# A change to a kernel

A Trainium2 kernel in raw Bass. Each change is traced through the code before it is run; then its result is given, and at the end why.

## The inputs

The reference program's inputs, by name, type and shape:

~~~text
x: float32 [16, 128, 128]
ctx_1024: float32 [16, 77, 128]
condB_pt: float32 [16]
condB_tau: float32 [16]
fside_BxS2_0: float32 [16, 77]
_lenS2: int32 [16]
L0_xcond_W_a: float32 [128, 128]
L0_xcond_W_c: float32 [128, 256]
L0_ffn_W1: float32 [8, 128, 512]
L0_ffn_b1: float32 [8, 512]
L0_ffn_W2: float32 [8, 512, 128]
L0_ffn_b2: float32 [8, 128]
L0_ffn_Wr: float32 [128, 8]
L0_ffn_br: float32 [8]
L0_ffn_gamma: float32 [128]
L0_ffn_beta: float32 [128]
L1_xcond_Wq: float32 [128, 128]
L1_xcond_bq: float32 [128]
L1_xcond_Wk: float32 [128, 128]
L1_xcond_bk: float32 [128]
L1_xcond_Wv: float32 [128, 128]
L1_xcond_bv: float32 [128]
L1_xcond_Wo: float32 [128, 128]
L1_xcond_bo: float32 [128]
L1_ffn_weight: float32 [128, 128]
L1_ffn_bias: float32 [128]
L2_xcond_Wq: float32 [128, 128]
L2_xcond_bq: float32 [128]
L2_xcond_Wk: float32 [128, 128]
L2_xcond_bk: float32 [128]
L2_xcond_Wv: float32 [128, 128]
L2_xcond_bv: float32 [128]
L2_xcond_Wo: float32 [128, 128]
L2_xcond_bo: float32 [128]
L2_ffn_W1: float32 [8, 128, 256]
L2_ffn_b1: float32 [8, 256]
L2_ffn_W3: float32 [8, 128, 256]
L2_ffn_b3: float32 [8, 256]
L2_ffn_W2: float32 [8, 256, 128]
L2_ffn_b2: float32 [8, 128]
L2_ffn_Wg: float32 [128, 8]
L2_ffn_bg: float32 [8]
L2_ffn_Wf: float32 [128, 128]
L2_ffn_bf: float32 [128]
L3_xcond_Wq: float32 [128, 128]
L3_xcond_bq: float32 [128]
L3_xcond_Wk: float32 [128, 128]
L3_xcond_bk: float32 [128]
L3_xcond_Wv: float32 [128, 128]
L3_xcond_bv: float32 [128]
L3_xcond_Wo: float32 [128, 128]
L3_xcond_bo: float32 [128]
L3_ffn_Wr: float32 [128, 4]
L3_ffn_br: float32 [4]
L3_ffn_We1: float32 [4, 128, 512]
L3_ffn_be1: float32 [4, 512]
L3_ffn_We2: float32 [4, 512, 128]
L3_ffn_be2: float32 [4, 128]
~~~

## The kernel

This version passes the check below. Parts that the changes do not touch are left out, as marked.

~~~python
from contextlib import ExitStack
import concourse.bass as bass
from concourse import mybir
F32 = mybir.dt.float32
BF16 = mybir.dt.bfloat16
I32 = mybir.dt.int32
U32 = mybir.dt.uint32
ACT = mybir.ActivationFunctionType
ALU = mybir.AluOpType
AX = mybir.AxisListType.X
NB = 16
T = 128
D = 128
# ... lines 14 to 16 left out
G = 4
NG = NB // G
Q4 = 4
F0 = 512
C0 = F0 // 128
# ... lines 22 to 26 left out
ROW_COUNTS = (("delta", NB), ("L0_ffn_b2", 8), ("L2_ffn_b2", 8), ("L3_ffn_be2", 4), ("L0_ffn_br", 1),
# ... lines 28 to 31 left out
ROW = {name: sum(n for _, n in ROW_COUNTS[:i]) for i, (name, _) in enumerate(ROW_COUNTS)}
NROWS = sum(n for _, n in ROW_COUNTS)
# ... lines 34 to 39 stand in the diff
        self.base, self.count, self.loop = 0, 0, None
    def link(self, instruction):
        self.count += 1
        instruction.then_inc(self.semaphore, 1)
        self.engine.wait_ge(self.semaphore, self.base + self.count)
# ... lines 45 to 52 left out
        self.base, self.count = self.loop[0] + (t - lo) * per_step, 0
    def leave(self, hi):
        start, lo, per_step = self.loop
        assert self.count == per_step, self.count
        self.base, self.count, self.loop = start + (hi - lo) * per_step, 0, None
def after(engine, semaphore, value):
    if not isinstance(value, int) or value > 0:
        engine.wait_ge(semaphore, value)
# ... lines 61 to 70 left out
def spread(ap, axis, n):
    shape = list(ap.shape)
    return ap.unsqueeze(axis).broadcast_to(shape[:axis] + [n] + shape[axis:])
# ... lines 74 to 82 left out
        def _(pool):
            numbers = sorted(PHASE_SEMAPHORES)
            while numbers:
                n = 1
                while n < len(numbers) and numbers[n] == numbers[0] + n:
                    n += 1
                pool.sem_clear(range(numbers[0], numbers[0] + n))
                del numbers[:n]
    PHASE_SEMAPHORES.clear()
class Fp6:
    def __init__(self, sb, name, blocks):
        wide, narrow = [128, blocks, MX_BLOCK], [128, blocks]
        self.x = sb(name, wide)
        self.step, self.near, self.off = sb(name + "_step", wide), sb(name + "_near", wide), sb(name + "_off", wide)
        self.scale, self.inverse = sb(name + "_scale", narrow), sb(name + "_inverse", narrow)
# ... lines 98 to 119 left out
def allocate(nc, ctx):
    r = Resident()
    def sb(name, shape, dt=F32):
        return ctx.enter_context(nc.sbuf_tensor(name, shape, dt))
# ... lines 124 to 126 left out
    r.ident = sb("ident", [128, 128])
    r.ones128 = sb("ones128", [16, 128])
    r.ones3 = sb("ones3", [128, 128], BF16)
    r.bias3 = sb("bias3", [128, NROWS, 128], BF16)
    r.head_mask = sb("head_mask", [D, H])
    r.tau = sb("tau", [128, NB])
    r.hid_cols = sb("hid_cols", [128, NCOLS])
    r.half_exp = sb("half_exp", [128, 8])
    r.eps = sb("eps", [128, 8])
    r.iota8 = sb("iota8", [128, 8])
    r.turned = {}
    for L in (1, 2, 3):
# ... lines 139 to 155 left out
    r.L3_We2 = sb("L3_We2", [128, 4, C0, D])
    r.L3_Wr = sb("L3_Wr", [D, 4])
    r.gamma = sb("gamma", [128, D])
# ... lines 159 to 165 stand in the diff
    r.banks = ctx.enter_context(nc.psum_tensor("banks", [128, 8, 512], F32))
    r.bank = [r.banks[:, i, :] for i in range(8)]
# ... lines 168 to 170 left out
def setup(nc, r, a, masks, raw):
    with ExitStack() as ctx:
        def sb(name, shape, dt=F32):
            return ctx.enter_context(nc.sbuf_tensor(name, shape, dt))
        def sem(name):
            return signal(ctx, nc.semaphore(name))
# ... lines 177 to 191 left out
            def _(sp):
                sp.dma_start(r.ctx_rows[:, :, :], a["ctx_1024"].rearrange("b s d -> s b d")).then_inc(ctx_loaded, 16)
                sp.dma_start(wa_nat[:, :], a["L0_xcond_W_a"]).then_inc(wc_loaded, 16)
                sp.dma_start(wc_nat[:, :], a["L0_xcond_W_c"]).then_inc(wc_loaded, 16)
                for n, (c0, cn) in COL.items():
                    sp.dma_start(colstack[c0:c0 + cn, :], a[n].rearrange("e (c p) -> (e c) p", p=128)).then_inc(col_loaded, 16)
                sp.dma_start(r.x[:, :, :], a["x"].rearrange("b t d -> t b d")).then_inc(x_loaded, 16)
                sp.wait_ge(x_loaded, 16)
# ... lines 200 to 266 left out
class Norm:
    def __init__(self, nc, ctx, name, n, r, buffers=1):
        self.nc, self.n, self.r, self.buffers = nc, n, r, buffers
        self.stats = ctx.enter_context(nc.sbuf_tensor(name + "_stats", [128, buffers, n, 6], F32))
        self.moments = ctx.enter_context(nc.sbuf_tensor(name + "_moments", [128, buffers, n, 2], F32))
# ... lines 272 to 275 left out
        self.rstd_ready = signal(ctx, nc.semaphore(name + "_rstd_ready"))
    def take_moments(self, order, p, tiles):
        for k, x in enumerate(tiles):
            ins = self.nc.vector.bn_stats(self.stats[:, p, k, :], x)
        order.settle(ins)
        for k in range(self.n):
            ins = self.nc.vector.bn_aggr(self.moments[:, p, k, :], self.stats[:, p, k, :])
        ins.then_inc(self.moments_ready, 1)
    def take_rstd(self, pool, p, i):
# ... lines 285 to 287 left out
        self.nc.gpsimd.tensor_tensor(self.rstd[:, p, :], self.var_eps[:, p, :], self.r.half_exp[:, 0:self.n], ALU.pow).then_inc(self.rstd_ready, 1)
    def apply(self, p, outs, tiles):
        for k, (o, x) in enumerate(zip(outs, tiles)):
            ins = self.nc.vector.tensor_scalar(o, x, self.moments[:, p, k, 0:1], self.rstd[:, p, k:k + 1], ALU.subtract, ALU.mult)
        return ins
class Masks:
    def __init__(self, nc, ctx):
        def sb(name, shape, dt=F32):
            return ctx.enter_context(nc.sbuf_tensor("mask_" + name, shape, dt))
        self.keep, self.neg, self.gauss = sb("keep", [128, NB, S]), sb("neg", [128, NB, S]), sb("gauss", [128, NB, S])
        self.idx_i, self.idx = sb("idx_i", [128, S], I32), sb("idx", [128, S])
        self.start, self.end, self.len_f = sb("start", [128, NB]), sb("end", [128, NB]), sb("len_f", [128, NB])
        self.p_t, self.len_i = sb("p_t", [128, NB]), sb("len_i", [128, NB], I32)
class Raw:
    def __init__(self, nc, ctx):
        def sb(name, shape, dt=F32):
            return ctx.enter_context(nc.sbuf_tensor("raw_" + name, shape, dt))
        self.qkv = sb("qkv", [D, 9, D])
        self.wo = sb("wo", [D, 3, D])
        self.wo_perm = sb("wo_perm", [D, 3, 4, 4, DH])
        self.rows = sb("rows", [NROWS, 128])
        self.rest = [sb(f"rest{k}", [NROWS, 128]) for k in range(2)]
# ... lines 310 to 381 stand in the diff
            return ctx.enter_context(nc.sbuf_tensor("wa_" + name, shape, dt))
        def two(name, shape):
            return [sb(f"{name}{p}", shape) for p in range(2)]
        def sem(name):
            return signal(ctx, nc.semaphore("wa_" + name))
        norm = Norm(nc, ctx, "wa_norm", G, r, buffers=2)
        xn, xnT = sb("xn", [T, G, D]), two("xnT", [D, G, T])
        keys = two("keys", [D, G, S])
        probs, pT = two("probs", [T, G, S]), sb("pT", [S, G, T])
        mx, total, rtotal = sb("mx", [T, G]), sb("total", [T, G]), sb("rtotal", [T, G])
        context, upd = sb("context", [D, G, T]), sb("upd", [T, G, D])
        order_s = sem("dve_order")
        xn_ready, front_psum, keys_ready, scores_psum = sem("xn_ready"), sem("front_psum"), sem("keys_ready"), sem("scores_psum")
# ... lines 395 to 399 left out
        b_xnT, b_keys, b_scores, b_pT, b_context = r.bank[0:5]
        b_out = r.bank[5:7]
# ... lines 402 to 404 left out
        def tiles(n):
            return slice(n * G, n * G + G)
        with nc.Block() as block:
# ... lines 408 to 443 left out
            def _(pool):
                g_ = nc.gpsimd
                order = Chain(g_, pool_order_s)
                for n in range(NG):
                    norm.take_rstd(pool, n % 2, n)
                    if n == 1:
                        nc.gpsimd.memset(r.bias3[:, :, :].rearrange("p n w -> p (n w)").bitcast(U32), 0)
                        pool.wait_ge(rows_loaded, 16 * len(ROW_COUNTS))
                        parts, rest = raw.parts, raw.rest
# ... lines 453 to 456 left out
                        g_.tensor_copy(parts[:, 2, :], rest[1][:, :]).then_inc(parts_made, 1)
                pool.wait_ge(w_loaded, 16 * 12)
                for L in range(3):
                    g_.tensor_copy(raw.wo_perm[:, L, :, :, :], raw.wo[:, L, :].rearrange("p (g j e) -> p j g e", g=4, j=4))
                link = order.link
                link(g_.memset(r.earlier[:, :], 1.0))
                g_.affine_select(out=r.earlier[:, :], in_=r.earlier[:, :], compare_op=ALU.is_gt, fill=0.0, base=0,
# ... lines 464 to 472 stand in the diff
            def _(dve):
                order = Chain(nc.vector, order_s, sem("settled"))
                link, v = order.link, nc.vector
                for t in STEPS:
                    n = t + 1
                    if group(n):
                        dve.wait_ge(norm.rstd_ready, n + 1)
                        after(dve, front_psum, n)
                        norm.apply(n % 2, [xn[:, k, :] for k in range(G)], [r.x[:, n * G + k, :] for k in range(G)]).then_inc(xn_ready, 1)
                    n = t
                    if group(n):
# ... lines 484 to 490 left out
                        v.tensor_tensor(p[:, :, :], p[:, :, :], spread(mx[:, :], 2, S), ALU.subtract).then_inc(shifted, 1)
# ... lines 492 to 538 left out
            def _(pe):
                m = nc.tensor
                for t in STEPS:
# ... lines 542 to 569 left out
                    if group(n):
                        pe.wait_ge(xn_ready, n + 1)
# ... lines 572 to 574 left out
                        m.matmul(b_keys[:, 0:G * S], r.WaT[:, :], r.ctx_cols[:, tiles(n), :], start=True, stop=True).then_inc(front_psum, 1)
                    n = t - 1
                    if group(n):
                        pe.wait_ge(context_ready, n + 1)
                        for k in range(G):
# ... lines 580 to 586 stand in the diff
        def several(n, name, shape):
            return [sb(f"{name}{p}", shape) for p in range(n)]
        def sem(name):
            return signal(ctx, nc.semaphore(f"at{L}_" + name))
        Wq, Wk, Wv, Wo = (r.turned[f"{n}{L}"] for n in ("Wq", "Wk", "Wv", "Wo"))
        norm = Norm(nc, ctx, f"at{L}_norm", G, r, buffers=2)
        kT, v_nat, tau_bq = sb("kT", [D, NB, S]), sb("v_nat", [S, NB, D]), sb("tau_bq", [D, NB])
        xn, xnT, qT = several(2, "xn", [T, D]), several(2, "xnT", [D, T]), several(2, "qT", [D, T])
# ... lines 595 to 598 left out
        mx, total, rtotal = sb("mx", [T, H]), sb("total", [T, H]), several(2, "rtotal", [T, H])
# ... lines 600 to 606 left out
        xn_ready, front_psum, front_taken = sem("xn_ready"), sem("front_psum"), sem("front_taken")
# ... lines 608 to 616 left out
        def bias(row):
            return r.bias3[:, ROW[f"L{L}_xcond_{row}"], :]
# ... lines 619 to 624 stand in the diff
                for p in range(2):
# ... lines 626 to 628 left out
                for t in STEPS:
                    n = t - 1
                    if valid(n):
                        pool.wait_ge(rtotal_ready, n + 1)
                        e = exps[n % EB]
                        p_.tensor_tensor(e[:, :, :], e[:, :, :], spread(rtotal[n % 2][:, :], 2, S), ALU.mult).then_inc(probs_ready, 1)
                    n = t + 3
                    if valid(n):
                        pool.wait_ge(kT_ready, 1)
                        after(pool, scores_psum, n - 1)
                        p_.tensor_tensor(k_wide[n % 2][:, :, :], spread(kT[:, n, :], 1, Q4), spread(r.mask4[:, :], 2, S),
                                         ALU.mult).then_inc(k_wide_ready, 1)
# ... lines 641 to 656 left out
            def _(dve):
                v = nc.vector
                order = Chain(nc.vector, order_s, sem("settled"))
                def moments(i):
                    after(dve, xn_ready, 4 * (i - 1))
                    norm.take_moments(order, i % 2, [r.x[:, n, :] for n in range(i * G, i * G + G)])
# ... lines 663 to 823 left out
        def sb(name, shape, dt=F32):
            return ctx.enter_context(nc.sbuf_tensor("rf_" + name, shape, dt))
        def two(name, shape):
            return [sb(f"{name}{p}", shape) for p in range(2)]
        def sem(name):
            return signal(ctx, nc.semaphore("rf_" + name))
        E, K = 8, 2
        xn = sb("xn_all", [T, NB, D])
        w1 = two("w1_", [D, K, F0])
        norm = Norm(nc, ctx, "rf_norm", G, r, buffers=NG)
        means, mean_of = sb("means", [D, NB]), sb("mean_of", [T, 1])
        logits, p_all, best, which = sb("logits", [NB, E]), sb("p_all", [NB, E]), sb("best", [NB, E]), sb("which", [NB, E], U32)
# ... lines 836 to 839 left out
        expert = sb("expert", [128, NB, K], I32)
        onehot, picked = sb("onehot", [128, NB * K, E]), sb("picked", [128, NB * K, C0, E])
        b1 = sb("b1", [128, NB * K, C0])
        xc, xnT = two("xc", [T, D]), two("xnT", [D, T])
        hidden = [[sb(f"hidden{p}{k}", [128, C0, T]) for k in range(K)] for p in range(2)]
        y, part = two("y", [T, D]), sb("part", [T, D])
        norm2 = Norm(nc, ctx, "rf_norm2", 1, r, buffers=2)
        order_s, order2_s = sem("dve_order"), sem("dve_order2")
        xn_all_ready, means_psum, means_ready, logits_psum = sem("xn_all_ready"), sem("means_psum"), sem("means_ready"), sem("logits_psum")
# ... lines 849 to 851 left out
        xc_ready, xnT_psum, xnT_ready = sem("xc_ready"), sem("xnT_psum"), sem("xnT_ready")
        hidden_psum, hidden_ready, out_psum, y_ready, x_done = sem("hidden_psum"), sem("hidden_ready"), sem("out_psum"), sem("y_ready"), sem("x_done")
        z_ready = sem("z_ready")
        b_small, b_xnT, b_out = r.bank[0], r.bank[0], (r.bank[5], r.bank[6])
# ... lines 856 to 890 left out
                def moments(i):
                    norm.take_moments(order, i, [r.x[:, n, :] for n in range(i * G, i * G + G)])
# ... lines 893 to 1048 left out
        def sb(name, shape, dt=F32):
            return ctx.enter_context(nc.sbuf_tensor("ql_" + name, shape, dt))
        def sem(name):
            return signal(ctx, nc.semaphore("ql_" + name))
        NBL = D // MX_BLOCK
        norm = Norm(nc, ctx, "ql_norm", G, r, buffers=2)
# ... lines 1055 to 1115 left out
            def _(act):
                s = nc.scalar
                act.wait_ge(wdT_psum, 1)
                s.activation(wdT[:, :], b_wd[:, 0:D], ACT.Copy).then_inc(wdT_ready, 1)
                for n in range(NG):
                    act.wait_ge(xdT_psum, n + 1)
                    after(act, y_psum, n)
                    s.activation(xdT[:, :, :], b_xdT[:, :], ACT.Copy).then_inc(xdT_ready, 1)
# ... lines 1124 to 1139 left out
def gated_ffn(nc, r):
    with ExitStack() as ctx:
        def sb(name, shape, dt=F32):
            return ctx.enter_context(nc.sbuf_tensor("gf_" + name, shape, dt))
        def two(name, shape):
            return [sb(f"{name}{p}", shape) for p in range(2)]
        def sem(name):
            return signal(ctx, nc.semaphore("gf_" + name))
        E, C = 8, 2
        U = E * C
        norm = Norm(nc, ctx, "gf_norm", G, r)
        xn, xnT = sb("xn", [T, G, D]), sb("xnT", [D, G, T])
        logits, p_all, mx, total, rtotal = sb("logits", [T, G, E]), sb("p_all", [T, G, E]), sb("mx", [T, G]), sb("total", [T, G]), sb("rtotal", [T, G])
        best, which, which_f = sb("best", [T, G, E]), sb("which", [T, G, E], U32), sb("which_f", [T, G, 2])
        hit, gate = [sb(f"hit{k}", [T, G, E]) for k in range(2)], sb("gate", [T, G, E])
# ... lines 1155 to 1158 left out
        xn_ready, xnT_psum, xnT_ready, logits_psum, shifted, exps_ready = sem("xn_ready"), sem("xnT_psum"), sem("xnT_ready"), sem("logits_psum"), sem("shifted"), sem("exps_ready")
        h13_psum, h3_ready, u_ready, hidden_ready = sem("h13_psum"), sem("h3_ready"), sem("u_ready"), sem("hidden_ready")
        out_psum, mixed_in, mixedT_psum, mixedT_ready, y_psum, x_done = sem("out_psum"), sem("mixed_in"), sem("mixedT_psum"), sem("mixedT_ready"), sem("y_psum"), sem("x_done")
        b_h1, b_h3, b_out = r.bank[0:2], r.bank[2:4], r.bank[4:6]
        b_xnT, b_small = r.bank[6], r.bank[7]
        c1, _ = COL["L2_ffn_b1"]
        c3, _ = COL["L2_ffn_b3"]
        with nc.Block() as block:
            @block.gpsimd
            def _(pool):
                with pool.Fori(0, NG, 1) as g:
                    norm.take_rstd(pool, 0, g)
# ... lines 1171 to 1298 left out
            def _(pe):
                m = nc.tensor
                tokens = xnT[:, :, :].rearrange("p g t -> p (g t)")
                def turn_xn(g):
                    pe.wait_ge(xn_ready, g + 1)
                    after(pe, mixedT_ready, g - 1)
                    for k in range(G):
                        last = m.transpose(b_xnT[:, T * k:T * k + T], xn[:, k, :], r.ident[:, :])
                    last.then_inc(xnT_psum, 1)
                def logit(g):
                    pe.wait_ge(xnT_ready, g + 1)
                    after(pe, shifted, g)
                    for k in range(G):
                        last = m.matmul(b_small[:, E * k:E * k + E], xnT[:, k, :], r.L2_Wg[:, :], start=True, stop=True)
                    last.then_inc(logits_psum, 1)
# ... lines 1314 to 1361 left out
                group(NG - 1, last=True)
                turn_mixed(NG - 1)
                final(NG - 1)
def switch_ffn(nc, r, out):
# ... lines 1366 to 1431 stand in the diff
            def _(dve):
# ... lines 1433 to 1504 stand in the diff
                m = nc.tensor
# ... lines 1506 to 1533 stand in the diff
                        after(pe, hidden_ready, s)
                        for c in range(C):
                            last = m.matmul(b_h[(s + 1) % 2][:, T * c:T * c + T], w1[(s + 1) % 2][:, 128 * c:128 * c + 128], rowsT[(s + 1) % 2][:, :],
                                            start=True, stop=True)
                        last.then_inc(h_psum, 1)
                    n = s + 2
# ... lines 1540 to 1548 stand in the diff
                        for c in range(C):
                            last = m.matmul(b_out[s % 2][:, 0:D], hidden[s % 2][:, c, :], r.L3_We2[:, chosen, c, :], start=False, stop=(c == C - 1))
                        last.then_inc(out_psum, 1)
def build(nc, a, out):
    with ExitStack() as ctx:
# ... lines 1554 to 1559 left out
                window_attention(nc, r, masks, raw, a)
            routed_ffn(nc, r, raw)
# ... lines 1562 to 1568 stand in the diff
_INS = ['x', 'ctx_1024', 'condB_pt', 'condB_tau', 'fside_BxS2_0', '_lenS2', 'L0_xcond_W_a', 'L0_xcond_W_c',
        'L0_ffn_W1', 'L0_ffn_b1', 'L0_ffn_W2', 'L0_ffn_b2', 'L0_ffn_Wr', 'L0_ffn_br', 'L0_ffn_gamma', 'L0_ffn_beta',
# ... lines 1571 to 1591 left out
~~~

## The check

Each version is built for the chip and then run in the instruction-level simulator with its race detector on. The run must end, and the outputs must be finite and agree with the reference within bounds. A version can fail by a data race, a semaphore race, a deadlock, NaN or inf, wrong values, a read of memory that it has not written, or a refusal by the build. The simulator fills memory that was never written with NaN and refuses most reads of bytes that still belong to an earlier tile. The race detector takes semaphore waits and drains, with what follows from them, as order. Queue order serves between TensorE's matmuls and transposes, except in the row-tile case below; on another engine it does not order a compute instruction's write after an earlier compute instruction's read, whatever the distance. It also counts as data races, when nothing orders them, two engines on one PSUM bank and 32-partition quadrant, reads included; two matmuls from different row tiles of one tiling mode into one bank and quadrant; and two Pool instructions in which different Q7 cores both read or both write the same 16 partitions, the cores being counted from each operand's start partition. A wait on an engine's compute instruction covers its earlier compute instructions. Most reads of SBUF or PSUM bytes last written under another tensor's name are refused, padding included.

## Change 1, to the kernel above

~~~diff
--- before.py
+++ after.py
@@ -34,6 +34,8 @@
 COL = {"L0_ffn_b1": (0, 32), "L2_ffn_b1": (32, 16), "L2_ffn_b3": (48, 16), "L3_ffn_be1": (64, 16)}
 NCOLS = 80
 FFN0_LOADS, BIG_LOADS = 9, 7
+SF_WIDTH, SF_ROWS = 2 * 128 + 1, 9 * 1024
+BLANK = 1.0e6
 class Chain:
     def __init__(self, engine, semaphore, settled=None):
         self.engine, self.semaphore, self.settled = engine, semaphore, settled
@@ -159,7 +161,9 @@
     r.beta = sb("beta", [128, D])
     r.mask4 = sb("mask4", [D, 4])
     r.earlier, r.iota128 = sb("earlier", [128, 128], BF16), sb("iota128", [128, 128])
-    r.lane, r.code, r.tile_rows = sb("lane", [128, 1]), sb("code", [128, 2 * NB]), sb("tile_rows", [128, NB])
+    r.lane = sb("lane", [128, 1])
+    r.blank = sb("blank", [128, SF_WIDTH])
+    r.sf_scratch = nc.dram_tensor("sf_scratch", (SF_ROWS, SF_WIDTH), F32, kind="Internal").ap()
     r.count_i = sb("count_i", [128, 128], I32)
     r.ones_rows = sb("ones_rows", [128, 128], BF16)
     r.delta3 = sb("delta3", [128, NB, S], BF16)
@@ -310,72 +314,68 @@
         self.parts = sb("parts", [NROWS, 3, 128], BF16)
         self.bias_dram = nc.dram_tensor("bias_parts", (3, NROWS, 128), BF16, kind="Internal").ap()
 class Dispatch:
-    def __init__(self, nc, ctx, name, r, E, K, slots):
-        self.nc, self.r, self.E, self.K, self.slots = nc, r, E, K, slots
+    def __init__(self, nc, ctx, name, r, scratch, E, K, width, block):
+        self.nc, self.r, self.scratch, self.E, self.K, self.width, self.block = nc, r, scratch, E, K, width, block
+        self.slots = slots = (NB * T * K + E * (block - 1)) // block
+        self.parts = NB * T // block
         def sb(n, shape, dt=F32):
             return ctx.enter_context(nc.sbuf_tensor(f"{name}_{n}", shape, dt))
-        A = NB * K
-        self.hit = sb("hit", [T, K, NB, E])
-        self.taken = sb("taken", [T, NB + 1, E], BF16)
-        self.over, self.tiles = sb("over", [T, E, NB]), sb("tiles", [T, E])
-        self.run, self.start = sb("run", [T, 2, E + 4]), sb("start", [T, E])
-        self.where, self.places = sb("where", [T, NB, E]), sb("places", [T, K, NB, E])
-        self.pos, self.pos_i = sb("pos", [T, A]), sb("pos_i", [T, A], I32)
-        self.slot_i, self.slot, self.row = sb("slot_i", [T, A], I32), sb("slot", [T, A]), sb("row", [T, A])
-        self.row_hot = sb("row_hot", [T, A, 128], BF16)
-        self.slot_hot, self.value = sb("slot_hot", [T, A, slots], BF16), sb("value", [T, A, 2, slots], BF16)
-        self.later, self.expert_f, self.expert = sb("later", [T, slots, E]), sb("expert_f", [T, slots]), sb("expert", [T, slots], I32)
-        self.token, self.empty = sb("token", [128, slots]), sb("empty", [128, slots])
-        self.source, self.target = sb("source", [128, slots], I32), sb("target", [128, slots], I32)
-    def clear(self, v):
-        v.memset(self.taken[:, NB:NB + 1, :], 0.0)
-        return v.memset(self.run[:, :, :], 0.0)
-    def count(self, m, b_rank):
-        E = self.E
-        out = b_rank[:, 0:(NB + 1) * E].rearrange("p (b e) -> p b e", e=E)
-        m.matmul(out, self.r.earlier[:, :], self.taken[:, :, :], start=True, stop=False, skip_group_check=True)
+        self.rows = sb("rows", [T, NB, width])
+        self.hit, self.taken = sb("hit", [T, K, NB, E]), sb("taken", [T, NB, E], BF16)
+        self.where, self.places = sb("where", [T, G, E]), sb("places", [T, K, G, E])
+        self.pos, self.pos_i = sb("pos", [T, K, NB]), sb("pos_i", [T, K, NB], I32)
+        self.base, self.limits, self.first = sb("base", [T, E]), sb("limits", [T, self.parts]), sb("first", [T, slots])
+        self.over, self.parts_of = sb("over", [T, E, self.parts]), sb("parts_of", [T, E])
+        self.run, self.start, self.jump = sb("run", [T, 2, 2 * E]), sb("start", [T, E]), sb("jump", [T, E])
+        self.later, self.jumps = sb("later", [T, slots, E - 1]), sb("jumps", [T, slots, E - 1])
+        self.expert_f, self.expert = sb("expert_f", [T, slots]), sb("expert", [T, slots], I32)
+        self.offset_f, self.offset = sb("offset_f", [T, slots]), sb("offset", [T, slots], I32)
+    def constants(self, v):
+        line = self.r.iota128
+        v.memset(self.run[:, :, :], 0.0)
+        v.tensor_scalar(self.base[:, :], line[:, 0:self.E], float(NB * T), None, ALU.mult)
+        v.tensor_scalar(self.limits[:, :], line[:, 0:self.parts], float(self.block), None, ALU.mult)
+        return v.tensor_scalar(self.first[:, :], line[:, 0:self.slots], float(self.block), None, ALU.mult)
+    def rank(self, m, bank, i):
+        E, lo = self.E, i * G
+        out = bank[:, 0:G * E].rearrange("p (b e) -> p b e", e=E)
+        m.matmul(out, self.r.earlier[:, :], self.taken[:, lo:lo + G, :], start=True, stop=False, skip_group_check=True)
+        for b in range(lo + G - 1):
+            to = max(b + 1 - lo, 0)
+            last = m.matmul(out[:, to:G, :], self.r.ones_rows[:, :], spread(self.taken[:, b, :], 1, G - to),
+                            start=False, stop=(b == lo + G - 2), skip_group_check=True)
+        return last
+    def total(self, m, bank):
         for b in range(NB):
-            last = m.matmul(out[:, b + 1:NB + 1, :], self.r.ones_rows[:, :], spread(self.taken[:, b, :], 1, NB - b),
-                            start=False, stop=(b == NB - 1), skip_group_check=True)
+            last = m.matmul(bank[:, 0:self.E], self.r.ones_rows[:, :], self.taken[:, b, :], start=(b == 0), stop=(b == NB - 1))
         return last
-    def take_starts(self, v, link, b_rank):
-        E, run = self.E, self.run
-        total = b_rank[:, NB * E:(NB + 1) * E]
-        link(v.tensor_tensor(self.over[:, :, :], spread(total, 2, NB), spread(self.r.tile_rows[:, :], 1, E), ALU.is_gt))
-        link(v.tensor_reduce(run[:, 0, 4:4 + E], self.over[:, :, :], AX, ALU.add))
+    def place(self, v, link, bank, i):
+        E, K, lo = self.E, self.K, i * G
+        rank = bank[:, 0:G * E].rearrange("p (b e) -> p b e", e=E)
+        link(v.tensor_tensor(self.where[:, :, :], rank, spread(self.base[:, :], 1, G), ALU.add))
+        link(v.tensor_tensor(self.places[:, :, :, :], self.hit[:, :, lo:lo + G, :], spread(self.where[:, :, :], 1, K), ALU.mult))
+        link(v.tensor_reduce(self.pos[:, :, lo:lo + G], self.places[:, :, :, :], AX, ALU.add))
+        return v.tensor_copy(self.pos_i[:, :, lo:lo + G], self.pos[:, :, lo:lo + G])
+    def scatter(self, g_, i, done):
+        for b in range(i * G, i * G + G):
+            for k in range(self.K):
+                g_.indirect_dma_start(self.scratch, bass.IndirectOffsetOnAxis(self.pos_i[:, k, b:b + 1], 0), self.rows[:, b, :], None).then_inc(done, 16)
+    def plan(self, v, link, bank):
+        E, n, run, r = self.E, self.slots, self.run, self.r
+        link(v.tensor_tensor(self.over[:, :, :], spread(bank[:, 0:E], 2, self.parts), spread(self.limits[:, :], 1, E), ALU.is_gt))
+        link(v.tensor_reduce(run[:, 0, E:2 * E], self.over[:, :, :], AX, ALU.add))
+        link(v.tensor_copy(self.parts_of[:, :], run[:, 0, E:2 * E]))
         now, step = 0, 1
-        link(v.tensor_copy(self.tiles[:, :], run[:, 0, 4:4 + E]))
         while step < E:
-            link(v.tensor_tensor(run[:, 1 - now, 4:4 + E], run[:, now, 4:4 + E], run[:, now, 4 - step:4 + E - step], ALU.add))
+            link(v.tensor_tensor(run[:, 1 - now, E:2 * E], run[:, now, E:2 * E], run[:, now, E - step:2 * E - step], ALU.add))
             now, step = 1 - now, 2 * step
-        return v.tensor_tensor(self.start[:, :], run[:, now, 4:4 + E], self.tiles[:, :], ALU.subtract)
-    def take_places(self, v, link, b_rank):
-        E, K = self.E, self.K
-        rank = b_rank[:, 0:NB * E].rearrange("p (b e) -> p b e", e=E)
-        link(v.scalar_tensor_tensor(self.where[:, :, :], spread(self.start[:, :], 1, NB), 128.0, rank, ALU.mult, ALU.add))
-        link(v.tensor_tensor(self.places[:, :, :, :], self.hit[:, :, :, :], spread(self.where[:, :, :], 1, K), ALU.mult))
-        link(v.tensor_reduce(self.pos[:, :].rearrange("p (k b) -> p k b", k=K), self.places[:, :, :, :], AX, ALU.add))
-        link(v.tensor_copy(self.pos_i[:, :], self.pos[:, :]))
-        link(v.tensor_scalar(self.slot_i[:, :], self.pos_i[:, :], 7, None, ALU.logical_shift_right))
-        link(v.tensor_copy(self.slot[:, :], self.slot_i[:, :]))
-        return v.scalar_tensor_tensor(self.row[:, :], self.slot[:, :], -128.0, self.pos[:, :], ALU.mult, ALU.add)
-    def mark_rows(self, v, lo, hi):
-        return v.tensor_tensor(self.row_hot[:, lo:hi, :], spread(self.row[:, lo:hi], 2, 128), spread(self.r.iota128[:, :], 1, hi - lo), ALU.is_equal)
-    def mark_slots(self, v, link):
-        A, n = NB * self.K, self.slots
-        link(v.tensor_tensor(self.slot_hot[:, :, :], spread(self.slot[:, :], 2, n), spread(self.r.iota128[:, 0:n], 1, A), ALU.is_equal))
-        v.tensor_scalar(self.value[:, :, 0, :], self.slot_hot[:, :, :], self.r.lane[:, 0:1], None, ALU.mult)
-        return v.tensor_tensor(self.value[:, :, 1, :], self.slot_hot[:, :, :], spread(self.r.code[:, 0:A], 2, n), ALU.mult)
-    def invert(self, m, b_table):
-        out = b_table[:, 0:2 * self.slots].rearrange("p (c s) -> p c s", c=2)
-        for a in range(NB * self.K):
-            last = m.matmul(out, self.row_hot[:, a, :], self.value[:, a, :, :], start=(a == 0), stop=(a == NB * self.K - 1))
-        return last
-    def take_experts(self, v, link):
-        E, n = self.E, self.slots
-        link(v.tensor_tensor(self.later[:, :, 1:E], spread(self.r.iota128[:, 0:n], 2, E - 1), spread(self.start[:, 1:E], 1, n), ALU.is_ge))
-        link(v.tensor_reduce(self.expert_f[:, :], self.later[:, :, 1:E], AX, ALU.add))
-        return v.tensor_copy(self.expert[:, :], self.expert_f[:, :])
+        v.tensor_scalar(self.jump[:, :], self.parts_of[:, :], -float(self.block), float(NB * T), ALU.mult, ALU.add)
+        link(v.tensor_tensor(self.start[:, :], run[:, now, E:2 * E], self.parts_of[:, :], ALU.subtract))
+        link(v.tensor_tensor(self.later[:, :, :], spread(r.iota128[:, 0:n], 2, E - 1), spread(self.start[:, 1:E], 1, n), ALU.is_ge))
+        v.tensor_reduce(self.expert_f[:, :], self.later[:, :, :], AX, ALU.add)
+        link(v.tensor_tensor(self.jumps[:, :, :], self.later[:, :, :], spread(self.jump[:, 0:E - 1], 1, n), ALU.mult))
+        link(v.tensor_reduce(self.offset_f[:, :], self.jumps[:, :, :], AX, ALU.add))
+        return v.tensor_tensor(self.offset[:, :], self.offset_f[:, :], self.first[:, :], ALU.add)
 def window_attention(nc, r, masks, raw, a):
     with ExitStack() as ctx:
         def sb(name, shape, dt=F32):
@@ -464,9 +464,7 @@
                                  pattern=[[1, 128]], channel_multiplier=-1)
                 link(g_.iota(r.count_i[:, :], [[1, 128]], base=0, channel_multiplier=0))
                 link(g_.tensor_copy(r.iota128[:, :], r.count_i[:, :]))
-                g_.tensor_scalar(r.tile_rows[:, :], r.iota128[:, 0:NB], 128.0, None, ALU.mult)
-                for k in range(2):
-                    g_.tensor_scalar(r.code[:, NB * k:NB * k + NB], r.iota128[:, 0:NB], 1.0 + 32.0 * k, None, ALU.add)
+                g_.memset(r.blank[:, :], BLANK)
                 link(g_.iota(r.count_i[:, 0:1], [[0, 1]], base=0, channel_multiplier=1))
                 g_.tensor_copy(r.lane[:, :], r.count_i[:, 0:1])
             @block.vector
@@ -580,7 +578,13 @@
                             last = m.matmul(b_out[n % 2][:, T * k:T * k + T], context[:, k, :], r.WcT[:, 0, :],
                                             start=False, stop=(k == G - 1), skip_group_check=True)
                         last.then_inc(out_psum, 1)
-def attention(nc, r, L):
+def blank_rows(sp, r, scratch, done):
+    n, width = scratch.shape[0] // 1024, scratch.shape[1]
+    for i in range(n):
+        part = scratch[1024 * i:1024 * i + 1024, :].rearrange("(p q) w -> p q w", q=8)
+        sp.dma_start(part, spread(r.blank[:, 0:width], 1, 8)).then_inc(done, 16)
+    sp.wait_ge(done, 16 * n)
+def attention(nc, r, L, blanks=None):
     with ExitStack() as ctx:
         def sb(name, shape, dt=F32):
             return ctx.enter_context(nc.sbuf_tensor(f"at{L}_" + name, shape, dt))
@@ -619,6 +623,11 @@
         def fronts(t):
             return max(0, t + 4)
         with nc.Block() as block:
+            if blanks is not None:
+                blanked = sem("blanked")
+                @block.sync
+                def _(sp):
+                    blank_rows(sp, r, blanks, blanked)
             @block.gpsimd
             def _(pool):
                 p_ = nc.gpsimd
@@ -1366,66 +1375,63 @@
     with ExitStack() as ctx:
         def sb(name, shape, dt=F32):
             return ctx.enter_context(nc.sbuf_tensor("sf_" + name, shape, dt))
-        def several(n, name, shape):
-            return [sb(f"{name}{p}", shape) for p in range(n)]
+        def several(n, name, shape, dt=F32):
+            return [sb(f"{name}{p}", shape, dt) for p in range(n)]
         def sem(name):
             return signal(ctx, nc.semaphore("sf_" + name))
-        E, C = 4, C0
-        SLOTS = (NB * T + E * 127) // 128
-        DEPTH = 4
+        E, C, DEPTH = 4, C0, 5
         norm = Norm(nc, ctx, "sf_norm", G, r, buffers=NG)
-        sort = Dispatch(nc, ctx, "sf_sort", r, E, 1, SLOTS)
-        xn, xnT = sb("xn", [T, NB, D]), several(2, "xnT", [D, G, T])
+        sort = Dispatch(nc, ctx, "sf_sort", r, r.sf_scratch, E, 1, SF_WIDTH, T)
+        SLOTS = sort.slots
+        xnT = several(2, "xnT", [D, G, T])
         logits = sb("logits", [T, NB, 8])
         best, which, which_f = sb("best", [T, NB, 8]), sb("which", [T, NB, 8], U32), sb("which_f", [T, NB])
-        rows, rowsT = several(DEPTH, "rows", [T, 2, D]), several(2, "rowsT", [D, T])
+        chosen_hot, picked, be1 = sb("chosen_hot", [128, SLOTS, E]), sb("picked", [128, SLOTS, C, E]), sb("be1", [128, SLOTS, C])
+        rows, rowsT = several(DEPTH, "rows", [T, SF_WIDTH]), several(2, "rowsT", [D, T])
         w1, hidden = several(2, "w1_", [D, F0]), several(2, "hidden", [128, C, T])
-        total = several(2, "total", [T, D])
-        pool_rows = nc.dram_tensor("sf_pool_rows", (NB * T, 2, D), F32, kind="Internal").ap()
+        total, target = several(2, "total", [T, D]), several(2, "target", [T, 1], I32)
         out_rows = out.rearrange("b t d -> (b t) d")
         order_s = sem("dve_order")
-        xn_ready, xnT_psum, xnT_ready, logits_psum = sem("xn_ready"), sem("xnT_psum"), sem("xnT_ready"), sem("logits_psum")
-        cleared, taken_ready, rank_psum, marked, table_psum, table_ready = sem("cleared"), sem("taken_ready"), sem("rank_psum"), sem("marked"), sem("table_psum"), sem("table_ready")
-        pooled = sem("pooled")
+        xn_ready, x_copied, xnT_psum, xnT_ready, logits_psum = sem("xn_ready"), sem("x_copied"), sem("xnT_psum"), sem("xnT_ready"), sem("logits_psum")
+        logits_taken, taken_ready, rank_psum, placed = sem("logits_taken"), sem("taken_ready"), sem("rank_psum"), sem("placed")
+        total_psum, planned, scattered, be1_ready = sem("total_psum"), sem("planned"), sem("scattered"), sem("be1_ready")
         fetched = [sem(f"fetched{p}") for p in range(DEPTH)]
         w1_ready, rowsT_psum, rowsT_ready, h_psum, hidden_ready = sem("w1_ready"), sem("rowsT_psum"), sem("rowsT_ready"), sem("h_psum"), sem("hidden_ready")
         out_psum, total_ready = sem("out_psum"), sem("total_ready")
         stored = [sem(f"stored{p}") for p in range(2)]
-        b_xnT, b_h, b_out = r.bank[0:2], r.bank[2:4], r.bank[4:6]
-        b_small, b_rank = r.bank[6], r.bank[7]
-        b_rowsT = r.bank[0:2]
-        b_table = r.bank[6]
+        b_xnT, b_logits, b_rank, b_total = r.bank[0:2], r.bank[2:4], r.bank[4:6], r.bank[6]
+        b_rowsT, b_h, b_out = r.bank[0:2], r.bank[2:4], r.bank[4:6]
         c1, _ = COL["L3_ffn_be1"]
         def slot(s):
             return 0 <= s < SLOTS
+        def tiles(i):
+            return range(i * G, i * G + G)
+        def four(i):
+            return slice(i * G, i * G + G)
         with nc.Block() as block:
             @block.sync
             def _(sp):
-                xs = pool_rows.rearrange("(b t) c d -> t b c d", b=NB)
-                sp.dma_start(xs[:, :, 1, :], r.x[:, :, :]).then_inc(pooled, 16)
-                for i in range(NG):
-                    sp.wait_ge(xn_ready, i + 1)
-                    four = slice(i * G, i * G + G)
-                    sp.dma_start(xs[:, four, 0, :], xn[:, four, :]).then_inc(pooled, 16)
-                sp.wait_ge(pooled, 16 * (NG + 1))
+                sp.wait_ge(planned, 1)
+                sp.wait_ge(scattered, 16 * NB)
+                for s in range(SLOTS):
+                    at = sp.value_load(sort.offset[0:1, s:s + 1], min_val=0, max_val=SF_ROWS - T)
+                    after(sp, total_ready, s - DEPTH + 1)
+                    sp.dma_start(rows[s % DEPTH][:, :], r.sf_scratch[bass.ds(at, T), :]).then_inc(fetched[s % DEPTH], 16)
+                for p in range(DEPTH):
+                    sp.wait_ge(fetched[p], 16 * ((SLOTS + DEPTH - 1 - p) // DEPTH))
             @block.gpsimd
             def _(pool):
                 g_ = nc.gpsimd
                 for i in range(NG):
                     norm.take_rstd(pool, i, i)
-                pool.wait_ge(pooled, 16 * (NG + 1))
-                pool.wait_ge(table_ready, 1)
-                def fetch(s):
-                    after(pool, total_ready, s - DEPTH + 1)
-                    g_.indirect_dma_start(rows[s % DEPTH][:, :, :].rearrange("p c d -> p (c d)"), None, pool_rows.rearrange("n c d -> n (c d)"),
-                                          bass.IndirectOffsetOnAxis(sort.source[:, s:s + 1], 0)).then_inc(fetched[s % DEPTH], 16)
-                for s in range(-DEPTH, SLOTS):
-                    if slot(s):
-                        pool.wait_ge(total_ready, s + 1)
-                        g_.indirect_dma_start(out_rows, bass.IndirectOffsetOnAxis(sort.target[:, s:s + 1], 0), total[s % 2][:, :], None,
-                                              bounds_check=NB * T - 1, oob_is_err=False).then_inc(stored[s % 2], 16)
-                    if slot(s + DEPTH):
-                        fetch(s + DEPTH)
+                for i in range(NG):
+                    pool.wait_ge(x_copied, i + 1)
+                    pool.wait_ge(placed, i + 1)
+                    sort.scatter(g_, i, scattered)
+                for s in range(SLOTS):
+                    pool.wait_ge(total_ready, s + 1)
+                    g_.indirect_dma_start(out_rows, bass.IndirectOffsetOnAxis(target[s % 2][:, 0:1], 0), total[s % 2][:, :], None,
+                                          bounds_check=NB * T - 1, oob_is_err=False).then_inc(stored[s % 2], 16)
                 for p in range(2):
                     pool.wait_ge(stored[p], 16 * ((SLOTS + 1 - p) // 2))
             @block.vector
@@ -1433,72 +1439,89 @@
                 v = nc.vector
                 order = Chain(nc.vector, order_s, sem("settled"))
                 link = order.link
-                sort.clear(v)
-                link(v.memset(logits[:, :, :], -3.0e38))
+                v.memset(logits[:, :, :], -3.0e38)
+                v.tensor_scalar(sort.rows[:, :, 2 * D], r.iota128[:, 0:NB], float(T), r.lane[:, 0:1], ALU.mult, ALU.add)
+                link(sort.constants(v))
                 def moments(i):
-                    norm.take_moments(order, i, [r.x[:, n, :] for n in range(i * G, i * G + G)])
+                    norm.take_moments(order, i, [r.x[:, n, :] for n in tiles(i)])
+                def normalise(i):
+                    dve.wait_ge(norm.rstd_ready, i + 1)
+                    norm.apply(i, [sort.rows[:, n, 0:D] for n in tiles(i)], [r.x[:, n, :] for n in tiles(i)]).then_inc(xn_ready, 1)
+                def choose(i):
+                    dve.wait_ge(logits_psum, i + 1)
+                    v.tensor_copy(logits[:, four(i), 0:E], b_logits[i % 2][:, 0:G * E].rearrange("p (b e) -> p b e", e=E)).then_inc(logits_taken, 1)
+                    dve.wait_ge(logits_taken, i + 1)
+                    for n in tiles(i):
+                        last = v.max(best[:, n, :], logits[:, n, :])
+                    link(last)
+                    for n in tiles(i):
+                        last = v.max_index(which[:, n, :], best[:, n, :], logits[:, n, :])
+                    link(last)
+                    link(v.tensor_copy(which_f[:, four(i)], which[:, four(i), 0]))
+                    link(v.tensor_tensor(sort.hit[:, 0, four(i), :], spread(which_f[:, four(i)], 2, E), spread(r.iota8[:, 0:E], 1, G), ALU.is_equal))
+                    v.tensor_copy(sort.taken[:, four(i), :], sort.hit[:, 0, four(i), :]).then_inc(taken_ready, 1)
+                def place(i):
+                    dve.wait_ge(rank_psum, i + 1)
+                    after(dve, placed, i)
+                    sort.place(v, link, b_rank[i % 2], i).then_inc(placed, 1)
                 moments(0)
-                for i in range(NG):
-                    if i + 1 < NG:
-                        moments(i + 1)
-                    tiles = range(i * G, i * G + G)
-                    dve.wait_ge(norm.rstd_ready, i + 1)
-                    norm.apply(i, [xn[:, n, :] for n in tiles], [r.x[:, n, :] for n in tiles]).then_inc(xn_ready, 1)
-                dve.wait_ge(logits_psum, 1)
-                link(v.tensor_copy(logits[:, :, 0:E], b_small[:, 0:NB * E].rearrange("p (b e) -> p b e", e=E)))
-                for n in range(NB):
-                    last = v.max(best[:, n, :], logits[:, n, :])
+                moments(1)
+                normalise(0)
+                moments(2)
+                normalise(1)
+                choose(0)
+                moments(3)
+                normalise(2)
+                place(0)
+                choose(1)
+                normalise(3)
+                place(1)
+                choose(2)
+                place(2)
+                choose(3)
+                place(3)
+                dve.wait_ge(total_psum, 1)
+                link(sort.plan(v, link, b_total))
+                v.tensor_copy(sort.expert[:, :], sort.expert_f[:, :]).then_inc(planned, 1)
+                link(v.tensor_tensor(chosen_hot[:, :, :], spread(sort.expert_f[:, :], 2, E), spread(r.iota8[:, 0:E], 1, SLOTS), ALU.is_equal))
+                cols = r.hid_cols[:, c1:c1 + E * C].rearrange("p (e c) -> p c e", c=C)
+                for c in range(C):
+                    last = v.tensor_tensor(picked[:, :, c, :], chosen_hot[:, :, :], spread(cols[:, c, :], 1, SLOTS), ALU.mult)
                 link(last)
-                for n in range(NB):
-                    last = v.max_index(which[:, n, :], best[:, n, :], logits[:, n, :])
-                link(last)
-                link(v.tensor_copy(which_f[:, :], which[:, :, 0]))
-                link(v.tensor_tensor(sort.hit[:, 0, :, :], spread(which_f[:, :], 2, E), spread(r.iota8[:, 0:E], 1, NB), ALU.is_equal))
-                v.tensor_copy(sort.taken[:, 0:NB, :], sort.hit[:, 0, :, :]).then_inc(taken_ready, 1)
-                dve.wait_ge(rank_psum, 1)
-                link(sort.take_starts(v, link, b_rank))
-                link(sort.take_places(v, link, b_rank))
-                link(sort.mark_slots(v, link))
-                sort.mark_rows(v, 0, NB).then_inc(marked, 1)
-                link(sort.take_experts(v, link))
-                dve.wait_ge(table_psum, 1)
-                lane, code = b_table[:, 0:SLOTS], b_table[:, SLOTS:2 * SLOTS]
-                link(v.tensor_copy(sort.token[:, :], lane))
-                v.tensor_scalar(sort.empty[:, :], code, 0.0, 8192.0, ALU.is_equal, ALU.mult)
-                link(v.scalar_tensor_tensor(sort.token[:, :], code, 128.0, sort.token[:, :], ALU.mult, ALU.add))
-                link(v.scalar_tensor_tensor(sort.token[:, :], sort.token[:, :], -128.0, sort.empty[:, :], ALU.add, ALU.add))
-                v.tensor_copy(sort.target[:, :], sort.token[:, :])
-                v.tensor_scalar(sort.source[:, :], sort.token[:, :], float(NB * T - 1), None, ALU.min).then_inc(table_ready, 1)
+                v.tensor_reduce(be1[:, :, :], picked[:, :, :, :], AX, ALU.add).then_inc(be1_ready, 1)
+                dve.wait_ge(planned, 1)
                 for s in range(-2, SLOTS):
                     if slot(s + 2):
                         chosen = dve.value_load(sort.expert[0:1, s + 2:s + 3], min_val=0, max_val=E - 1)
                         after(dve, h_psum, s + 1)
                         v.tensor_copy(w1[s % 2][:, :], r.L3_We1[:, chosen, :]).then_inc(w1_ready, 1)
                     if slot(s):
+                        row = rows[s % DEPTH]
                         dve.wait_ge(out_psum, s + 1)
                         dve.wait_ge(fetched[s % DEPTH], 16 * (s // DEPTH + 1))
                         after(dve, stored[s % 2], 16 * (s // 2))
-                        v.tensor_tensor(total[s % 2][:, :], b_out[s % 2][:, 0:D], rows[s % DEPTH][:, 1, :], ALU.add).then_inc(total_ready, 1)
+                        v.tensor_copy(target[s % 2][:, :], row[:, 2 * D:2 * D + 1])
+                        v.tensor_tensor(total[s % 2][:, :], b_out[s % 2][:, 0:D], row[:, D:2 * D], ALU.add).then_inc(total_ready, 1)
             @block.scalar
             def _(act):
                 s_ = nc.scalar
                 for i in range(NG):
+                    s_.activation(sort.rows[:, four(i), D:2 * D], r.x[:, four(i), :], ACT.Copy).then_inc(x_copied, 1)
                     act.wait_ge(xnT_psum, i + 1)
-                    after(act, logits_psum, 0)
+                    after(act, logits_psum, i - 1)
                     s_.activation(xnT[i % 2][:, :, :], b_xnT[i % 2][:, :], ACT.Copy).then_inc(xnT_ready, 1)
-                act.wait_ge(table_ready, 1)
+                act.wait_ge(be1_ready, 1)
                 for s in range(-2, SLOTS):
                     if slot(s + 2):
                         act.wait_ge(rowsT_psum, s + 3)
                         after(act, h_psum, s + 1)
                         s_.activation(rowsT[s % 2][:, :], b_rowsT[s % 2][:, 0:T], ACT.Copy).then_inc(rowsT_ready, 1)
                     if slot(s + 1):
-                        chosen = act.value_load(sort.expert[0:1, s + 1:s + 2], min_val=0, max_val=E - 1)
                         act.wait_ge(h_psum, s + 2)
                         after(act, out_psum, s)
                         for c in range(C):
                             last = s_.activation(hidden[(s + 1) % 2][:, c, :], b_h[(s + 1) % 2][:, T * c:T * c + T], ACT.Relu,
-                                                 bias=r.hid_cols[:, bass.ds(chosen * C + (c1 + c), 1)])
+                                                 bias=be1[:, s + 1, c:c + 1])
                         last.then_inc(hidden_ready, 1)
             @block.tensor
             def _(pe):
@@ -1506,28 +1529,38 @@
                 def turn_xn(i):
                     pe.wait_ge(xn_ready, i + 1)
                     after(pe, xnT_ready, i - 1)
-                    for k in range(G):
-                        last = m.transpose(b_xnT[i % 2][:, T * k:T * k + T], xn[:, i * G + k, :], r.ident[:, :])
+                    for k, n in enumerate(tiles(i)):
+                        last = m.transpose(b_xnT[i % 2][:, T * k:T * k + T], sort.rows[:, n, 0:D], r.ident[:, :])
                     last.then_inc(xnT_psum, 1)
                 def logit(i):
+                    after(pe, logits_taken, i - 1)
+                    o = b_logits[i % 2]
+                    m.matmul(o[:, 0:G * E], r.ones3[:, :], spread(r.bias3[:, ROW["L3_ffn_br"], 0:E], 1, G), start=True, stop=False, skip_group_check=True)
                     pe.wait_ge(xnT_ready, i + 1)
                     for k in range(G):
-                        n = i * G + k
-                        last = m.matmul(b_small[:, E * n:E * n + E], xnT[i % 2][:, k, :], r.L3_Wr[:, :], start=False, stop=(n == NB - 1), skip_group_check=True)
-                    return last
-                m.matmul(b_small[:, 0:NB * E], r.ones3[:, :], spread(r.bias3[:, ROW["L3_ffn_br"], 0:E], 1, NB), start=True, stop=False, skip_group_check=True)
+                        last = m.matmul(o[:, E * k:E * k + E], xnT[i % 2][:, k, :], r.L3_Wr[:, :], start=False, stop=(k == G - 1), skip_group_check=True)
+                    last.then_inc(logits_psum, 1)
+                def rank(i):
+                    pe.wait_ge(taken_ready, i + 1)
+                    after(pe, placed, i - 1)
+                    sort.rank(m, b_rank[i % 2], i).then_inc(rank_psum, 1)
                 turn_xn(0)
-                for i in range(NG):
-                    if i + 1 < NG:
-                        turn_xn(i + 1)
-                    last = logit(i)
-                last.then_inc(logits_psum, 1)
-                pe.wait_ge(taken_ready, 1)
-                sort.count(m, b_rank).then_inc(rank_psum, 1)
-                pe.wait_ge(marked, 1)
-                sort.invert(m, b_table).then_inc(table_psum, 1)
-                pe.wait_ge(table_ready, 1)
+                logit(0)
+                turn_xn(1)
+                logit(1)
+                turn_xn(2)
+                rank(0)
+                logit(2)
+                turn_xn(3)
+                rank(1)
+                logit(3)
+                rank(2)
+                rank(3)
+                sort.total(m, b_total).then_inc(total_psum, 1)
+                pe.wait_ge(planned, 1)
                 for s in range(-2, SLOTS):
+                    if slot(s):
+                        chosen = pe.value_load(sort.expert[0:1, s:s + 1], min_val=0, max_val=E - 1)
                     if slot(s + 1):
                         pe.wait_ge(rowsT_ready, s + 2)
                         pe.wait_ge(w1_ready, s + 2)
@@ -1540,9 +1573,10 @@
                     if slot(n):
                         pe.wait_ge(fetched[n % DEPTH], 16 * (n // DEPTH + 1))
                         after(pe, rowsT_ready, n - 1)
-                        m.transpose(b_rowsT[n % 2][:, 0:T], rows[n % DEPTH][:, 0, :], r.ident[:, :]).then_inc(rowsT_psum, 1)
+                        m.transpose(b_rowsT[n % 2][:, 0:T], rows[n % DEPTH][:, 0:D], r.ident[:, :]).then_inc(rowsT_psum, 1)
                     if slot(s):
-                        chosen = pe.value_load(sort.expert[0:1, s:s + 1], min_val=0, max_val=E - 1)
+                        if s < 2:
+                            pe.wait_ge(placed, NG)
                         after(pe, total_ready, s - 1)
                         m.matmul(b_out[s % 2][:, 0:D], r.ones3[:, :], r.bias3[:, ROW["L3_ffn_be2"] + chosen, :], start=True, stop=False)
                         pe.wait_ge(hidden_ready, s + 1)
@@ -1562,7 +1596,7 @@
         attention(nc, r, 1)
         clear_semaphores(nc)
         quantized_linear(nc, r)
-        attention(nc, r, 2)
+        attention(nc, r, 2, blanks=r.sf_scratch)
         gated_ffn(nc, r)
         attention(nc, r, 3)
         switch_ffn(nc, r, out)
~~~

### Trace

1. The diff, in order.
   - Constants `SF_WIDTH` = 257, `SF_ROWS` = 9216 and `BLANK` = 1e6 are added.
   - Residents `code` and `tile_rows` go. `blank` [128,257] and the DRAM tensor `sf_scratch` (9216 x 257) come.
   - `Dispatch` is rewritten: tokens go to per-expert regions of the scratch, and slots are fetched from computed offsets.
   - In window attention, Pool drops three instructions and adds a memset of `blank`.
   - `blank_rows` is added. `attention` for L=2 runs it on SP with semaphore `blanked`.
   - `switch_ffn` changes buffers, banks (logits 2-3, rank 4-5, total 6), semaphores and the order on DVE and PE. Fetches move to SP, and Pool scatters. Biases come from `be1`.

2. Blank fill. `g_.memset(r.blank[:, :], BLANK)` covers all 257 columns. It touches neither neighbour: `iota128` is linked before it, and `count_i` is another tensor. The removed instructions wrote only `tile_rows` and `code`. In `blank_rows`, n = 9216//1024 = 9. Each part is 128 x 8 rows and the source is `blank` repeated 8 times. The DMA rules allow a source to repeat. Each DMA has 1024 runs of 1028 bytes, far below 65,535 per engine. `sp.wait_ge(done, 16 * n)` waits for 144, so all 9216 rows have landed before that block ends.

3. Constants in switch. SLOTS = (2048 + 4*127)//128 = 19 and parts = 16. `limits` is 0..1920, `base` is 0, 2048, 4096, 6144, and `first` is 0..2304. The memsets, the token column `rows[:, :, 2D]` = 128*b + lane and these lines all precede `link(sort.constants(v))`. A wait on the last one covers the earlier ones.

4. Are all ranks right? `earlier` holds column > partition, so the first matmul counts earlier tokens of the same tile. For i=0, b = 0, 1, 2 add to tiles 1.., 2.., 3. For i=1, b = 0..3 add to all four (`to` = 0), and b = 4, 5, 6 add to tiles 1.., 2.., 3. For i=3, b runs to 14 and stop is at 14. The first matmul has start=True over all 16 columns and no other group is open in that bank. `total` sums 16 tiles with ones, so every partition holds the same counts.

5. Plan. `over` counts limits below the expert's total; a count of 2048 gives 16 parts. `run` is 8 wide: step 1 reads 3:7 and step 2 reads 2:6, with zeros below 4. Both passes are linked. `jump` has no link of its own, but the later linked `start` covers it before `jumps`. `expert_f` is covered the same way. The offset is 128s + sum of (2048 - 128*parts) over passed experts = 2048e + 128(s - start[e]). An expert with no parts adds 2048 and is stepped over.

6. Can a fetch leave the blanked rows? The worst case is e=3, start 0, s=18: 6144 + 2304 = 8448, ending at 8576. That is under 9216 and under max_val 9088. Tail rows past expert 3's parts are therefore blank or expert 3's own unused rows. No unwritten read arises.

7. Front-end on the PE. `turn_xn(i)` writes bank i%2 after `xnT_ready` i-1, which is the copy of group i-2. `logit(i)` waits for `logits_taken` i-1: at i=2 that is 1, so group 0's DVE read is over. Act overwrites `xnT[i%2]` after `logits_psum` i-1, so group i-2's matmuls are over. `rank(i)` waits for `placed` i-1, whose last instruction follows the bank read. Same-bank reads and writes are ordered.

8. Deadlock? DVE runs moments 0 and 1, normalise 0, moments 2, normalise 1, choose 0. PE turn 0 and logit 0 serve choose 0. DVE then does moments 3 and normalise 2 before place 0. PE needs turn 1, logit 1 and turn 2 (`xn_ready` 3) before rank 0, and normalise 2 has supplied it. Place 1 needs logit 2, turn 3 (`xn_ready` 4, given by normalise 3) and rank 1 (`taken_ready` 2, given by choose 1). Choose 2 needs logit 2, place 2 needs logit 3 and rank 2 (taken 3), and choose 3 needs logit 3. Rank 3 then has taken 4 and placed 2. The chain runs through.

9. Reuse inside `place`. `where`, `places` and `pos` are small buffers. `after(dve, placed, i)` holds place(i) until place(i-1)'s final copy is complete, and the inner steps are linked. `hit` was linked in `choose`. In `choose`, the self-wait on `logits_taken` orders the copy before `v.max`.

10. Scatter. Pool waits for `x_copied` i+1 (Act's columns 128..255) and `placed` i+1 on DVE, which covers columns 0..127, column 256 and `pos_i`. Positions are unique because rank is unique within an expert. Sixteen DMAs raise `scattered`, and its only wait is for the full 256, so no partial count is trusted. Act writes D:2D while PE reads 0:D, which are disjoint bytes.

11. SP. It waits for `planned` and `scattered` 256. `offset` was linked before the copy that raises `planned`, so `value_load` is ordered. Slot 5 reuses `rows[0]` and waits for `total_ready` 1. That covers DVE's `target` and `total` reads, and PE's transpose came before `out_psum` 1. Slot 18 waits for 14, given by slot 13, the last user of buffer 3. Final waits are 4,4,4,4,3 times 16, for 19 slots. Each buffer has its own semaphore.

12. Main loop banks. PE waits for `planned`, which DVE raises after every logits, rank and total read. Banks 2-3 and 4-5 are then free for `b_h` and `b_out`. Banks 0-1 are free because PE had waited for `xnT_ready` 4. The extra `placed` wait is already met.

13. `be1`: `chosen_hot` is linked, four `picked` products are linked at the last, and the reduce raises `be1_ready`, which Act awaits. The column for expert e, chunk c is `c1 + 4e + c`, as the removed dynamic bias had it.

14. Target and total. DVE waits for `stored[s%2]` 16*(s//2) before writing either: s=2 waits for 16, s=18 for 144. Pool waits for `total_ready` s+1, which covers the `target` copy before it. Blank rows give index 1,000,000, above `bounds_check` 2047 with `oob_is_err=False`, so they are dropped. Values of 1e6 stay finite and reach only their own token's column.

15. Operands. `where` and `over` read one PSUM tensor each. `total` adds one PSUM and one SBUF tensor. Pool touches no PSUM. All matmul outputs fit one bank.

16. Space and semaphores. The resident part grows by 836 bytes per partition. The switch phase grows by a few KiB, mainly `rows` at 16448 against `xn` at 8192, with `row_hot`, `value` and `slot_hot` gone. Semaphores grow by three there, and by one in attention 2. The totals rest on omitted lines and cannot be formed.

17. Weighing. No fault was found. The riskiest new access is SP's dynamic read of `sf_scratch` after blanking and scattering. `sp.wait_ge(scattered, 16 * NB)` and the 144 wait in `blank_rows` close it. What remains is an unseen space, register or semaphore limit. The forecast is a pass.

Verdict before the run: it passes the check (chance of passing: 80 in 100).

### Result

The version passed the check. It also gave the right result on a Trainium2 chip.

## Why change 1 passed

A near version read memory that it had not written, or went out of bounds:

~~~text
RuntimeError: Attempt to read data for sbuf tensor sf_sort_rows (id: 278) accessed memory that's potentially conflicting with
  - at3_kT (line 590, 
~~~

From that version to this one:

~~~diff
--- before.py
+++ after.py
@@ -35,5 +35,5 @@
 NCOLS = 80
 FFN0_LOADS, BIG_LOADS = 9, 7
-SF_WIDTH, SF_ROWS = 2 * 128 + 2, 9 * 1024
+SF_WIDTH, SF_ROWS = 2 * 128 + 1, 9 * 1024
 BLANK = 1.0e6
 class Chain:
~~~

The easiest place to break is the whole-row scatter. `scatter` sends `self.rows[:, b, :]`, every column of a tensor allocated as `[T, NB, width]`, so each column needs a writer under the name `sf_sort_rows`. With `SF_WIDTH` = 2 * 128 + 1 = 257 there are exactly three writers. `norm.apply` fills `0:D`, Act's Copy fills `D:2 * D`, and the DVE `tensor_scalar` fills column `2 * D` = 256. The waits on `x_copied` and `placed` put all three before the scatter.

The near version differs only in the constant, 2 * 128 + 2 = 258. Column 257 then has no writer, yet the scatter still reads it. Its message names `sf_sort_rows` and the earlier tensor `at3_kT`, whose bytes lay there. The reading instruction is not named; the scatter is the likely one, being the only printed reader of whole rows of `sort.rows`.

The deciding rule is the check's: most reads of SBUF or PSUM bytes last written under another tensor's name are refused, padding included. Such a column would carry stale bytes into the scratch, but no printed line uses it after the fetch. Harm on a chip from the near version is therefore not expected, and not run. The present version did give the right result on a chip.

The trace in hindsight. The forecast was right. Step 10 decided it: it assigns columns 0..127, 128..255 and 256 to their writers and places the waits before the scatter, which fills all 257 columns. The near version fails on one column more. Step 17 ranks SP's dynamic fetch as riskiest instead; the near run points at the scatter's source row. Recounting gives the same 836 bytes, 19 slots, offset 8448 with end 8576, a scatter total of 256, final fetch waits for 4, 4, 4, 4 and 3 DMAs, and three more semaphores. Step 16 could not total the space, because lines are left out; the successful build settles that doubt and the semaphore limit.

To carry over. When a change packs several fields into one row buffer that a DMA then moves whole, add up the columns each writer fills and compare the sum with the allocated width, since one spare column is a read of unwritten bytes.
